# A change to a kernel

A Trainium2 kernel in raw Bass. Each change is traced through the code before it is run; then its result is given, and at the end why.

## The inputs

The reference program's inputs, by name, type and shape:

~~~text
L0_attn_a_x: float32 [8, 512, 512]
L0_attn_a_W_x: float32 [160, 512]
L0_attn_a_W_dt: float32 [512, 128]
L0_attn_a_b_dt: float32 [512]
L0_attn_a_A_log: float32 [512, 16]
L0_attn_a_D_param: float32 [512]
L0_attn_b_Wq: float32 [512, 512]
L0_attn_b_bq: float32 [512]
L0_attn_b_Wk: float32 [128, 512]
L0_attn_b_bk: float32 [128]
L0_attn_b_Wv: float32 [128, 512]
L0_attn_b_bv: float32 [128]
L0_attn_b_Wo: float32 [512, 512]
L0_attn_b_bo: float32 [512]
L0_ffn_gate_w: float32 [64, 512]
L0_ffn_w_gate: float32 [64, 512, 352]
L0_ffn_w_up: float32 [64, 512, 352]
L0_ffn_w_down: float32 [64, 352, 512]
L0_ffn_sw_gate: float32 [512, 704]
L0_ffn_sw_up: float32 [512, 704]
L0_ffn_sw_down: float32 [704, 512]
~~~

## The kernel

This version passes the check below. Parts that the changes do not touch are left out, as marked.

~~~python
from contextlib import ExitStack
import numpy as np
import concourse.bass as bass
from concourse import mybir
FP32 = mybir.dt.float32
BF16 = mybir.dt.bfloat16
I32 = mybir.dt.int32
ALU = mybir.AluOpType
ACT = mybir.ActivationFunctionType
AXIS_X = mybir.AxisListType.X
P = 128
BATCH, SEQ, H = 8, 512, 512
T = BATCH * SEQ
NT = T // P
QT = SEQ // P
HC = H // P
NSTATE, DT_RANK = 16, 128
HEADS, KV_HEADS, HEAD = 16, 4, 32
KV = KV_HEADS * HEAD
REP = HEADS // KV_HEADS
# ... lines 21 to 33 left out
NG = 2
Y_BANKS, DA_BANKS, S_BANKS = (0, 1), (2, 3, 4), [5, 6, 7]
# ... lines 36 to 40 left out
SC = (SHARED + P - 1) // P
LAST_S = SHARED - (SC - 1) * P
OUT = 3
# ... lines 44 to 49 left out
NXA, NSC = 3, 6
DIRECT = (6, 5)
RING_W, RING_X, RING_Y = (5, 4), (3, 2), (4, 2)
BESIDE_SCAN = 7
class Signal:
    def __init__(self, prog, name, keys, by=1, shared=False):
        self.shared = shared
        self.sem = prog.ctx.enter_context(prog.nc.semaphore(name))
        self.name, self.by, self.keys, self.sent = name, by, list(keys), 0
# ... lines 59 to 61 left out
    def up(self, *key):
        assert self.shared or self.keys[self.sent:self.sent + 1] == [key], (self.name, key, self.sent)
        self.sent += 1
        return self.sem, self.by
class Ring:
# ... lines 67 to 69 left out
        self.made = Signal(prog, name + "_made", products)
# ... lines 71 to 77 left out
    def before(self, *key):
        i = self.index[key] - len(self.banks)
        return self.products[i] if i >= 0 else None
class Queue:
    def __init__(self, engine):
        self.engine, self.past = engine, {}
    def wait_ge(self, signal, *key):
        value = signal.value[key]
        if self.past.get(signal.name, 0) < value:
            self.past[signal.name] = value
            self.engine.wait_ge(signal.sem, value)
    def wait_bank(self, ring, *key):
        before = ring.before(*key)
        if before is not None:
            self.wait_ge(ring.taken(*before), *before)
# ... lines 93 to 162 left out
def scan_plan():
    plan = [("x_in", 0), ("scan_w",)]
    for step in prepare_steps(0):
# ... lines 166 to 168 left out
    coming, beside = iter(()), iter(())
# ... lines 170 to 178 left out
    for k in range(NSTEP + 2):
        if k + 1 < NSTEP:
            plan += [("feed", k + 1)]
        if k < NSTEP:
            b, c, g = step_of(k)
            plan += [("scan", k), ("weigh_c", k)]
            if c % 2 == 0 and k // 2 + NBC - 1 < NSTEP // 2 and k > 0:
                plan += [("bc_in", k // 2 + NBC - 1)]
            if k % STEPS == 8 and b + 1 < BATCH:
                coming = prepare_steps(b + 1)
        if k >= 2:
            b0, c0, g0 = step_of(k - 2)
            if g0 == GROUPS - 1:
                plan += [("x1", b0, c0)]
                if c0 == HC - 1 and b0 < BESIDE_SCAN:
                    while begun or (b0 >= 2 and ("hid", 0, b0 - 2, SC - 1) not in plan):
                        piece = next(pieces)
# ... lines 196 to 198 left out
        if 0 < k <= NSTEP:
            plan += next(coming, [])
            more = next(beside, None)
            if more is not None:
                plan += more
                if more[-1][0] == "xn_out" and b + 1 < BATCH:
# ... lines 205 to 207 left out
            elif k * 5 % 9 < 5:
                piece = next(pieces, [])
# ... lines 210 to 212 left out
    while begun:
        piece = next(pieces)
# ... lines 215 to 218 left out
def unit_list(m, done):
    begun = set(done)
    units = []
    for q in range(BATCH):
# ... lines 223 to 230 left out
def rest_plan(m, fronted, done, early):
    nw, nx = RING_W[m], RING_X[m]
    ahead = nw - 2
    plan = [("route_w", m)]
    plan += [("xt_in", m, q) for q in range(fronted, min(fronted + 2, BATCH))]
# ... lines 236 to 243 left out
    def spend(n):
        out = []
        while n > 0 and units and quad_of(units[-1]) in ready:
            out += units.pop()
            n -= 1
        return out
    def front(q):
        for step in front_steps(m, q):
            yield step
        ready.add(q)
        if q + 2 < BATCH:
            yield [("xt_in", m, q + 2)]
    fronts = list(range(fronted, BATCH))
    if fronted == 0:
        fronts = fronts[1:]
        for step in front(0):
            plan += step
    for q in range(BATCH):
        coming = list(front(fronts[q])) if q < len(fronts) else []
        plan += [("route0", m, q)]
        for step in coming[:3]:
            plan += step
        plan += spend(early[0])
        plan += [("route1", m, q)]
        for step in coming[3:]:
            plan += step
# ... lines 270 to 281 left out
    for p in range(NPAIR + 1):
# ... lines 283 to 289 left out
        if p < NPAIR:
            plan += [("flip", m, p)]
            if p + 1 < NPAIR:
                plan += [("xturn", m, p + 1)]
            plan += spend(len(units) - left * (NPAIR - 1 - p) // NPAIR)
            if p + 1 + nx < NPAIR:
                plan += [("gather", m, p + 1 + nx)]
        if p > 0:
# ... lines 298 to 348 stand in the diff
        self.signals = []
        base = ctx.enter_context(nc.sbuf_tensor("arena", [P, ARENA], FP32))
        self.bank = [ctx.enter_context(nc.psum_tensor(f"bank{i}", [P, BANK], FP32)) for i in range(8)]
        scan, done = scan_plan()
        first = rest_plan(0, BESIDE_SCAN, done, (1, 0, 1))
        second = rest_plan(1, 0, [], (3, 3, 1))
        stages = [scan, first, attention_plan(), second]
        self.plan = [("constants",)]
        for i, stage in enumerate(stages):
            self.plan += stage + [("barrier", i)]
        self.memory(Arena(base))
        self.semaphores(stages)
    def memory(self, sb):
# ... lines 362 to 365 left out
        self.turned = [sb.cut([HC, BANK]) for _ in range(2)]
        self.ff_xnT = [{q: self.turned[q % 2] for q in range(BESIDE_SCAN)}, {}]
        after = sb.at
        self.scan_memory(sb)
        sb.at = after
        self.ff_xnT[0][BATCH - 1] = sb.cut([HC, BANK])
# ... lines 372 to 376 left out
        for q in range(BATCH):
# ... lines 378 to 381 left out
    def feed_forward(self, sb, m, nlogits):
# ... lines 383 to 387 left out
        f["logits"] = [sb.cut([QT, E]) for _ in range(nlogits)]
# ... lines 389 to 392 left out
        f["so"] = [sb.cut([H]) for _ in range(OUT)]
        f["ids"] = sb.cut([NT], I32)
        f["work"] = self.norm_work(sb)
    def scan_memory(self, sb):
# ... lines 397 to 401 left out
        self.xin = [sb.cut([QT, H]) for _ in range(2)]
        self.s_xn = sb.cut([QT, H])
        self.s_xnT = [sb.cut([HC, SEQ]) for _ in range(2)]
        self.dt = [sb.cut([HC, SEQ]) for _ in range(2)]
        self.dtx = [sb.cut([HC, SEQ]) for _ in range(2)]
        self.dtr = sb.cut([SEQ])
        self.bcs = sb.cut([SEQ])
        self.bc = [sb.cut([2, NG, SEQ]) for _ in range(NBC)]
        self.hb = [sb.cut([NG, SEQ]) for _ in range(HB)]
        self.s_work = self.norm_work(sb)
    def rest_memory(self, sb, m):
# ... lines 413 to 416 left out
        f["xe"] = [sb.cut([ROW]) for _ in range(RING_X[m])]
        f["ye"] = [f["spare"]] + [sb.cut([H]) for _ in range(RING_Y[m] - 1)]
        def weights():
            return sb.cut([HC, INTER]), sb.cut([HC, INTER]), sb.cut([IC, H])
        f["ring"] = [weights() for _ in range(RING_W[m] - 2)]
        region = sb.at
        f["xt"] = [sb.cut([QT, H]) for _ in range(2)]
        f["xn"] = sb.cut([QT, H])
        f["score"] = [sb.cut([QT, E + 2]) for _ in range(2)]
        f["marked"] = sb.cut([QT, E + 2])
        f["mask"] = [sb.cut([QT, E]) for _ in range(2)]
        f["less"], f["sum"], f["inv"] = (sb.cut([QT]) for _ in range(3))
        f["top"], f["six"] = (sb.cut([QT, 8]) for _ in range(2))
        f["rank"], f["code"], f["list"] = (sb.cut([SEQ]) for _ in range(3))
        f["slot"], f["empty"], f["tok"] = (sb.cut([CAP]) for _ in range(3))
# ... lines 432 to 434 left out
        f["ring"] += [weights() for _ in range(2)]
        f["xeT"] = [sb.cut([HC, PAIR]) for _ in range(2)]
        f["sg"], f["hid"] = sb.cut([INTER]), sb.cut([INTER])
        f["hT"] = [sb.cut([IC, PAIR]) for _ in range(2)]
    def attention_memory(self, sb):
        self.wq, self.wk, self.wv = sb.cut([HC, H]), sb.cut([HC, KV]), sb.cut([HC, KV])
        self.wo = sb.cut([HC, H])
# ... lines 442 to 444 left out
        self.xa = [sb.cut([QT, H]) for _ in range(NXA)]
        self.a_xn, self.a_xnT = sb.cut([QT, H]), sb.cut([HC, SEQ])
        self.qT = [sb.cut([REP, SEQ]) for _ in range(2)]
        self.kT = [sb.cut([SEQ]) for _ in range(2)]
        self.vv = [sb.cut([QT, KV]) for _ in range(2)]
        self.sc = [sb.cut([SEQ]) for _ in range(NSC)]
        self.pr = [sb.cut([KV_HEADS, COLS]) for _ in range(2)]
        self.prT = sb.cut([KV_HEADS, COLS])
        self.nb, self.den, self.rden = (sb.cut([2, KV_HEADS]) for _ in range(3))
        self.yT = sb.cut([REP, SEQ])
        self.a_work = self.norm_work(sb)
    def keys(self, *kinds, parts=None):
        found = [i[1:] for i in self.plan if i[0] in kinds]
        return found if parts is None else [(*k, p) for k in found for p in parts]
    def counter(self, name, *kinds, parts=None, by=1, where=None):
        keys = self.keys(*kinds, parts=parts)
        return Signal(self, name, [k for k in keys if where is None or where(*k)], by)
    def semaphores(self, stages):
        sig = self.counter
        made_by = {"turn": "turn", "bc": "bc", "dtr": "dtr", "dt": "dt", "gate": "gate", "sg": "sg", "su": "su",
                   "sd": "sd", "fold": "fold", "merge": "merge", "lists": "lists", "xturn": "xturn", "down": "down", "proj": "proj",
                   "values": "values", "pflip": "pflip", "weigh": "weigh", "wo": "wo"}
        taken_by = {"turned": ("turn", "act"), "bc_out": ("bc", "act"), "dtr_out": ("dtr", "act"),
# ... lines 468 to 475 stand in the diff
            products, takes = [], []
            for kind, *key in stage:
                if kind in made_by:
# ... lines 479 to 485 stand in the diff
            self.rings.append(Ring(self, f"ring{i}", banks[i], products, takes))
        self.stage_done = Signal(self, "stage_done", [(i, n) for i in range(4) for n in range(5)], shared=True)
        self.consts_set = Signal(self, "consts_set", [(i,) for i in range(2)])
        self.summed_up = sig("stats_made", "stats")
        self.varied = sig("varied", "stats")
        self.lifted = sig("var_lifted", "rstd")
        self.rooted = sig("rooted", "rstd", where=lambda n: self.applier(n) == "act")
# ... lines 493 to 499 stand in the diff
        self.bc_stored = sig("bc_stored", "bc_out", by=16)
        self.soft_exp, self.soft_ln = sig("soft_exp", "soft_exp"), sig("soft_ln", "soft_ln")
        self.dt_ready, self.dtx_ready = sig("dt_ready", "dt_sum"), sig("dtx_ready", "dtx")
        self.bc_in = [sig(f"bc_in{r}", "bc_in", by=16, where=lambda n, r=r: n % NBC == r) for r in range(NBC)]
        self.decayed, self.scanned = sig("decayed", "scan", parts=range(NG)), sig("scanned", "scan", parts=range(NG))
        self.fed = sig("fed", "feed")
        self.weighted = {"pool": sig("weighted_pool", "weigh_c"), "dve": sig("weighted_dve", "scan")}
        self.y_summed = sig("y_summed", "sum")
        self.x1_added = sig("x1_added", "x1")
        self.x1_stored = [sig(f"x1_stored{s}", "x1", by=16, where=lambda b, c, s=s: c == HC - 1 and b % 2 == s)
                          for s in range(2)]
        self.gate_w = sig("gate_w", "ff_w", by=16)
        self.shared_w = sig("shared_w", "ff_w", parts=range(4), by=16)
        self.xn_out = sig("xn_out", "xn_out", by=16)
        self.y_copied = sig("y_copied", "xn_out", by=16, where=lambda m, q: q >= DIRECT[m])
        self.xt_in = [sig(f"xt_in{s}", "xt_in", by=16, where=lambda m, q, s=s: q % 2 == s) for s in range(2)]
        self.so_in = [sig(f"so_in{s}", "fetch", by=16,
                          where=lambda m, q, t, s=s: q < DIRECT[m] and (q * QT + t) % OUT == s) for s in range(OUT)]
        self.so_stored = [sig(f"so_out{s}", "so", by=16,
                              where=lambda m, q, t, s=s: q < DIRECT[m] and (q * QT + t) % OUT == s)
# ... lines 520 to 525 left out
        self.route_set = sig("route_set", "route_w", parts=range(2))
        self.pads_out = sig("pads_out", "pads", parts=range(2), by=16)
        steps = ("max", "less", "inv", "score", "top", "six", "marked", "mask")
        self.routed = Signal(self, "routed", [(m, q, s) for m, q in self.keys("route0") for s in steps])
        self.score_exp = sig("score_exp", "route0")
        self.score_out = [sig(f"score_out{s}", "route1", by=16, where=lambda m, q, s=s: q % 2 == s) for s in range(2)]
# ... lines 532 to 534 left out
        self.xe_in = [sig(f"xe_in{s}", "gather", by=16, where=lambda m, p, s=s: p % RING_X[m] == s) for s in range(3)]
        self.up_in = [sig(f"up_in{r}", "w_up", parts=range(2), by=16,
                          where=lambda m, e, i, r=r: e % RING_W[m] == r) for r in range(5)]
        self.down_in = [sig(f"down_in{r}", "w_down", parts=range(2), by=16,
                            where=lambda m, e, i, r=r: e % RING_W[m] == r) for r in range(5)]
        self.gate_made, self.up_made = sig("gate_made", "up"), sig("up_made", "up")
        self.gated, self.hidden = sig("gated", "up"), sig("hidden", "up")
        self.flipped, self.hid_turned = sig("flipped", "flip"), sig("hid_turned", "flip")
        self.scaled = sig("scaled", "give", where=lambda m, k, half: half == 0)
        self.xa_in = [sig(f"xa_in{s}", "xa_in", by=16, where=lambda b, s=s: b % NXA == s) for s in range(NXA)]
        self.attn_w = sig("attn_w", "attn_w", parts=range(9), by=16)
        self.amask_set = sig("amask_set", "attn_w", parts=range(2))
        self.biased = sig("biased", "bias")
# ... lines 548 to 554 stand in the diff
            return self.xin[n[1] % 2], self.s_xn, self.s_work
        if n[0] == "A":
            return self.xa[n[1] % NXA], self.a_xn, self.a_work
        _, m, q = n
        if m == 0 and q < BESIDE_SCAN:
# ... lines 560 to 565 stand in the diff
    def ring_of(self, n):
        if n[0] == "S" or n[0] == "F" and n[1] == 0 and n[2] < BESIDE_SCAN:
            return self.rings[0]
        return self.rings[2 if n[0] == "A" else 1 if n[1] == 0 else 3]
    def turned_to(self, n, c):
        if n[0] == "S":
            return self.s_xnT[n[1] % 2][:, c, :]
        if n[0] == "A":
            return self.a_xnT[:, c, :]
        return self.ff_xnT[n[1]][n[2]][:, c, :]
    def ring_with(self, *key):
        return next(r for r in self.rings if key in r.index)
    def da_bank(self, k, n):
        return DA_BANKS[(k * NG + n) % len(DA_BANKS)]
    def norm_before(self, n):
        mine = [k for k, in self.keys("apply") if self.norm(k)[1] is self.norm(n)[1]]
        i = mine.index(n)
        return mine[i - 1] if i else None
def tensor_engine(p, eng):
    nc, bank, PE = p.nc, p.bank, Queue(eng)
    def constants():
        PE.wait_ge(p.consts_set, 1)
    def barrier(i):
        eng.drain().then_inc(*p.stage_done.up(i, 0))
        PE.wait_ge(p.stage_done, i, 4)
    def turn(n, c):
        ring = p.ring_of(n)
        out, xn = bank[ring.bank("turn", n, c)], p.norm(n)[1]
        PE.wait_bank(ring, "turn", n, c)
        PE.wait_ge(p.normed(n), n)
        for t in range(QT):
            chunk = xn[:, t, c * P:(c + 1) * P]
            if n[0] == "F":
                chunk = xn.rearrange("p t (m c) -> p t c m", c=HC)[:, t, c, :]
            i = nc.tensor.transpose(out[:, t * P:(t + 1) * P], chunk, p.ident)
        i.then_inc(*ring.made.up("turn", n, c))
    def project(b, key, cols, n):
        ring, s = p.rings[0], b % 2
        out = bank[ring.bank(*key)]
        PE.wait_bank(ring, *key)
        PE.wait_ge(ring.taken_by["act"], "turn", ("S", b), HC - 1)
        PE.wait_ge(p.scan_w, 3)
        for c in range(HC):
            i = nc.tensor.matmul(out[0:n, :], p.wx[:, c, cols], p.s_xnT[s][:, c, :], start=c == 0, stop=c == HC - 1)
        i.then_inc(*ring.made.up(*key))
    def bc(b):
        project(b, ("bc", b), slice(DT_RANK, DT_RANK + 2 * NSTATE), 2 * NSTATE)
    def dtr(b):
        project(b, ("dtr", b), slice(0, DT_RANK), DT_RANK)
# ... lines 615 to 620 left out
    def y_sum(k):
# ... lines 622 to 631 left out
        for n, by in enumerate(("pool", "dve")):
            PE.wait_ge(p.weighted[by], k)
# ... lines 634 to 637 left out
    def gate(m, q):
        f = ("F", m, q)
        ring = p.ring_of(f)
# ... lines 641 to 644 left out
        PE.wait_ge(ring.taken_by["act"], "turn", f, HC - 1)
# ... lines 646 to 650 left out
    def shared_gate(m, q, j):
        ring, f = p.ring_with("sg", m, q, j), p.ff[m]
        xnT = p.ff_xnT[m][q]
        turned = p.ring_of(("F", m, q))
        PE.wait_ge(p.shared_w, m, 3)
        PE.wait_ge(turned.taken_by["act"], "turn", ("F", m, q), HC - 1)
# ... lines 657 to 687 left out
        up = p.ring_with("su", m, q, SC - 1)
# ... lines 689 to 694 left out
    def fold(m, i):
# ... lines 696 to 698 left out
        PE.wait_ge(p.routed, m, 2 * i + 1, "mask")
        for h in range(2):
            for t in range(QT):
                x = nc.tensor.matmul(out[h * E:(h + 1) * E, t * P:(t + 1) * P], f["mask"][h][:, t, :], p.ident,
                                     start=True, stop=True)
# ... lines 704 to 736 left out
        for w, made in ((0, p.gate_made), (1, p.up_made)):
# ... lines 738 to 767 left out
    def attn_project(b, r):
        ring = p.rings[2]
        out = bank[ring.bank("proj", b, r)]
        PE.wait_bank(ring, "proj", b, r)
        PE.wait_ge(p.attn_w, 8)
        PE.wait_ge(ring.taken_by["act"], "turn", ("A", b), HC - 1)
# ... lines 774 to 776 left out
        i.then_inc(*ring.made.up("proj", b, r))
    def attn_values(b):
        ring = p.rings[2]
        out = bank[ring.bank("values", b)]
        PE.wait_bank(ring, "values", b)
# ... lines 782 to 785 left out
        i.then_inc(*ring.made.up("values", b))
    def score(k):
# ... lines 788 to 790 left out
        PE.wait_ge(p.rings[2].taken_by["dve"], "values", b)
        if k > 0:
            PE.wait_ge(p.masked, k - 1, KV_HEADS - 1)
# ... lines 794 to 797 left out
    def probs_flip(n, c, j):
        ring = p.rings[2]
        out = bank[ring.bank("pflip", n, c, j)]
        PE.wait_bank(ring, "pflip", n, c, j)
# ... lines 802 to 808 left out
        i.then_inc(*ring.made.up("pflip", n, c, j))
    def weigh(n):
        ring, b = p.rings[2], n // REP
        out = bank[ring.bank("weigh", n)]
        PE.wait_bank(ring, "weigh", n)
        PE.wait_ge(ring.taken_by["act"], "pflip", n, KV_HEADS - 1, 2)
        PE.wait_ge(ring.taken_by["dve"], "pflip", n, KV_HEADS - 1, 1)
# ... lines 816 to 820 left out
        i.then_inc(*ring.made.up("weigh", n))
    def attn_out(b, t):
        ring = p.rings[2]
        out = bank[ring.bank("wo", b, t)]
        PE.wait_ge(ring.taken_by["act"], "weigh", b * REP + REP - 1)
        PE.wait_bank(ring, "wo", b, t)
# ... lines 827 to 829 left out
        i.then_inc(*ring.made.up("wo", b, t))
    work = {"constants": constants, "barrier": barrier, "turn": turn, "bc": bc, "dtr": dtr, "dt": dt, "sum": y_sum,
# ... lines 832 to 835 left out
        if kind in work:
            work[kind](*key)
def vector_engine(p, eng):
    nc, bank, V = p.nc, p.bank, Queue(eng)
    def constants():
        V.wait_ge(p.consts_set, 1)
    def barrier(i):
        eng.drain().then_inc(*p.stage_done.up(i, 1))
        V.wait_ge(p.stage_done, i, 4)
    def stats(n):
        x, _, (st, mv, _, _) = p.norm(n)
        if n[0] == "S":
            V.wait_ge(p.x_in[n[1] % 2], n[1])
        elif n[0] == "A":
            V.wait_ge(p.xa_in[n[1] % NXA], n[1])
# ... lines 851 to 861 left out
    def apply(n):
        if p.applier(n) != "dve":
            return
        x, xn, (_, mv, rstd, _) = p.norm(n)
        before = p.norm_before(n)
        if before is not None:
            ring = p.ring_of(before)
            V.wait_ge(ring.made, "turn", before, HC - 1)
            if before[0] == "F":
                V.wait_ge(p.xn_out, before[1], before[2])
        V.wait_ge(p.rstd_made, n)
        for t in range(QT):
            i = nc.vector.tensor_scalar(xn[:, t, :], x[:, t, :], mv[:, t, 0:1], rstd[:, t:t + 1],
                                        ALU.subtract, ALU.mult)
        i.then_inc(*p.normed(n).up(n))
# ... lines 877 to 886 left out
    def scan(k):
# ... lines 888 to 891 left out
        for n in range(NG):
            V.wait_ge(p.decayed, k, n)
            nc.vector.tensor_tensor_scan(out=banks[n][:, :] if n else h[:, n, :], data0=banks[n][:, :], data1=h[:, n, :],
                                         initial=0.0, op0=ALU.mult, op1=ALU.add).then_inc(*p.scanned.up(k, n))
        V.wait_ge(p.bc_in[k // 2 % NBC], k // 2)
        V.wait_ge(p.scanned, k, NG - 1)
        nc.vector.tensor_tensor(out=h[:, NG - 1, :], in0=banks[NG - 1][:, :], in1=p.bc[k // 2 % NBC][:, 1, NG - 1, :],
                                op=ALU.mult).then_inc(*p.weighted["dve"].up(k))
# ... lines 900 to 905 left out
    def hidden(m, q, j):
# ... lines 907 to 914 left out
        nc.vector.tensor_tensor(out=f["shT"][rows, j, :], in0=f["ssg"][rows, :],
                                in1=bank[ring.bank("su", m, q, j)][rows, :],
                                op=ALU.mult).then_inc(*ring.taken_by["dve"].up("su", m, q, j))
# ... lines 918 to 935 left out
    def route0(m, q):
# ... lines 937 to 943 left out
        nc.vector.tensor_scalar(f["less"], f["less"], -1.0, None, ALU.mult).then_inc(*p.routed.up(m, q, "less"))
    def route1(m, q):
        f, s = p.ff[m], q % 2
        score, marked = f["score"][s], f["marked"]
# ... lines 948 to 951 left out
        nc.vector.tensor_tensor(out=own, in0=own, in1=over(f["inv"], 2, E),
                                op=ALU.mult).then_inc(*p.routed.up(m, q, "score"))
        V.wait_ge(p.routed, m, q, "score")
# ... lines 955 to 967 left out
        nc.vector.tensor_scalar(f["mask"][s], marked[:, :, 0:E], -2.0, None,
                                ALU.is_equal).then_inc(*p.routed.up(m, q, "mask"))
# ... lines 970 to 978 left out
    def fold(m, i):
        ring, f = p.rings[1 + 2 * m], p.ff[m]
        V.wait_ge(ring.made, "fold", m, i)
        nc.vector.scalar_tensor_tensor(out=f["code"], in0=f["rank"], scalar=float(-2 * SEQ * i),
                                       in1=bank[ring.bank("fold", m, i)][:, :], op0=ALU.add,
                                       op1=ALU.mult).then_inc(*ring.taken_by["dve"].up("fold", m, i))
        V.wait_ge(ring.taken_by["dve"], "fold", m, i)
        pick((m, i), f["code"], f["list"][:, i * CAP:(i + 1) * CAP])
    def merge(m):
        ring, f = p.rings[1 + 2 * m], p.ff[m]
        V.wait_ge(ring.made, "merge", m)
        nc.vector.tensor_copy(f["list"][0:E, NQP * CAP:], bank[ring.bank("merge", m)][0:E, 0:NQP * CAP]).then_inc(
# ... lines 991 to 993 left out
        pick((m,), f["list"][0:E, :], slot)
        V.wait_ge(p.picked, m, LAST_PICK)
        nc.vector.scalar_tensor_tensor(out=empty, in0=slot, scalar=0.0, in1=f["count"][0:E, :], op0=ALU.is_equal,
                                       op1=ALU.mult).then_inc(*p.slotted.up(m, 0))
        V.wait_ge(p.slotted, m, 0)
        nc.vector.tensor_tensor(out=tok, in0=empty, in1=slot, op=ALU.subtract).then_inc(*p.slotted.up(m, 1))
# ... lines 1000 to 1019 left out
    def expert_hidden(m, k):
# ... lines 1021 to 1025 left out
        nc.vector.tensor_tensor(out=f["hid"], in0=f["sg"], in1=bank[2][:, 0:INTER],
                                op=ALU.mult).then_inc(*p.hidden.up(m, k))
    def attn_w():
        V.wait_ge(p.amask_set, 1)
    def projected(b, r):
        ring = p.rings[2]
        V.wait_ge(ring.made, "proj", b, r)
        V.wait_ge(p.attn_w, 8)
        if b >= 2:
            V.wait_ge(ring.made, "weigh", (b - 1) * REP - 1)
        nc.vector.scalar_tensor_tensor(out=p.qT[b % 2][:, r, :] if r < REP else p.kT[b % 2],
                                       in0=bank[ring.bank("proj", b, r)][:, :],
                                       scalar=p.bq[:, r:r + 1] if r < REP else p.bk[:, 0:1], in1=p.rope,
                                       op0=ALU.add, op1=ALU.mult).then_inc(*ring.taken_by["dve"].up("proj", b, r))
    def valued(b):
        ring = p.rings[2]
        V.wait_ge(ring.made, "values", b)
        nc.vector.tensor_tensor(out=p.vv[b % 2],
                                in0=bank[ring.bank("values", b)][:, :].rearrange("p (t k) -> p t k", t=QT),
                                in1=over(p.bv, 1, QT), op=ALU.add).then_inc(*ring.taken_by["dve"].up("values", b))
    def masked(k, c):
        width = (QT - k % QT) * P
        i = k * KV_HEADS + c
        V.wait_ge(p.scored, k, c)
        if i >= NSC:
            V.wait_ge(p.exped, *divmod(i - NSC, KV_HEADS))
        nc.vector.tensor_tensor_reduce(out=p.sc[i % NSC][:, 0:width], in0=bank[c][:, 0:width],
                                       in1=p.amask[:, SEQ - width:], scale=-SCALE, scalar=3e38, op0=ALU.add,
                                       op1=ALU.min,
                                       accum_out=p.nb[:, k % 2, c:c + 1]).then_inc(*p.masked.up(k, c))
    def divide(k):
        V.wait_ge(p.exped, k, KV_HEADS - 1)
# ... lines 1058 to 1060 left out
    def probs_flipped(n, c, j):
# ... lines 1062 to 1064 left out
        V.wait_ge(ring.made, "pflip", n, c, j)
        if n > 0:
            V.wait_ge(ring.made, "weigh", n - 1)
        first, width = TURNED_AT[1], (QT - 1) * P
        nc.vector.tensor_copy(p.prT[:, c, first:first + width],
                              bank[ring.bank("pflip", n, c, j)][:, 0:width]).then_inc(
                                  *ring.taken_by["dve"].up("pflip", n, c, j))
    def x3(b, t):
        ring, x = p.rings[2], p.xa[b % NXA]
        V.wait_ge(p.biased, b)
        V.wait_ge(ring.made, "wo", b, t)
        nc.vector.tensor_tensor(out=x[:, t, :], in0=x[:, t, :], in1=bank[ring.bank("wo", b, t)][:, :],
                                op=ALU.add).then_inc(*ring.taken_by["dve"].up("wo", b, t))
    work = {"constants": constants, "barrier": barrier, "stats": stats, "apply": apply, "decay_w": decay_w,
# ... lines 1079 to 1085 stand in the diff
def scalar_engine(p, eng):
    nc, bank, A = p.nc, p.bank, Queue(eng)
    def constants():
        A.wait_ge(p.consts_set, 1)
    def barrier(i):
        eng.drain().then_inc(*p.stage_done.up(i, 2))
        A.wait_ge(p.stage_done, i, 4)
    def apply(n):
        if p.applier(n) != "act":
            return
        x, xn, (_, _, rstd, shift) = p.norm(n)
        before = p.norm_before(n)
        if before is not None:
            A.wait_ge(p.ring_of(before).made, "turn", before, HC - 1)
            if before[0] == "F":
                A.wait_ge(p.xn_out, before[1], before[2])
        A.wait_ge(p.rstd_made, n)
        for t in range(QT):
            i = nc.scalar.activation(xn[:, t, :], x[:, t, :], ACT.Identity, bias=shift[:, t:t + 1],
                                     scale=rstd[:, t:t + 1])
        i.then_inc(*p.normed(n).up(n))
    def turned(n, c):
        ring = p.ring_of(n)
        A.wait_ge(ring.made, "turn", n, c)
# ... lines 1110 to 1113 left out
        if n[0] == "A" and n[1] > 0:
            A.wait_ge(ring.made, "values", n[1] - 1)
        nc.scalar.copy(p.turned_to(n, c), bank[ring.bank("turn", n, c)][:, :]).then_inc(
            *ring.taken_by["act"].up("turn", n, c))
# ... lines 1118 to 1130 left out
    def dt_out(b, c):
# ... lines 1132 to 1137 left out
        nc.scalar.activation(p.dtx[s][:, c, :], out[:, :], ACT.Abs, bias=p.par[:, c, 0:1])
        nc.scalar.activation(p.dt[s][:, c, :], out[:, :], ACT.Relu,
                             bias=p.par[:, c, 0:1]).then_inc(*ring.taken_by["act"].up("dt", b, c))
    def soft_exp(b, h):
        soft = halves(p.dtx[b % 2], h)
        A.wait_ge(p.rings[0].taken_by["act"], "dt", b, HC - 1)
        nc.scalar.activation(soft, soft, ACT.Exp, scale=-1.0).then_inc(*p.soft_exp.up(b, h))
    def soft_ln(b, h):
        soft = halves(p.dtx[b % 2], h)
        A.wait_ge(p.soft_exp, b, 1)
        nc.scalar.activation(soft, soft, ACT.Ln, bias=1.0).then_inc(*p.soft_ln.up(b, h))
# ... lines 1149 to 1151 left out
    def decay(k):
# ... lines 1153 to 1155 left out
        for n in range(NG):
            before, last = divmod(k * NG + n - len(DA_BANKS), NG)
            if before >= 0 and last:
                A.wait_ge(p.weighted["dve"], before)
            elif before >= 0:
                A.wait_ge(p.scanned, before, last)
# ... lines 1162 to 1164 left out
    def logit(m, q):
        f = p.ff[m]
        ring, n = p.ring_of(("F", m, q)), len(f["logits"])
# ... lines 1168 to 1172 left out
    def silu(m, q, j):
# ... lines 1174 to 1176 left out
        if (q, j) != (0, 0):
            before = ("su", m, q, j - 1) if j else ("su", m, q - 1, SC - 1)
            A.wait_ge(p.ring_with(*before).taken_by["dve"], *before)
        nc.scalar.activation(f["ssg"][P - n:, :], bank[ring.bank("sg", m, q, j)][0:n, :],
                             ACT.Silu).then_inc(*ring.taken_by["act"].up("sg", m, q, j))
    def route0(m, q):
# ... lines 1183 to 1186 left out
        for t in range(QT):
            i = nc.scalar.activation(f["score"][s][:, t, 0:E], f["logits"][q % len(f["logits"])][:, t, :], ACT.Exp,
                                     bias=f["less"][:, t:t + 1], accum_out=f["sum"][:, t:t + 1])
# ... lines 1190 to 1208 left out
            A.wait_ge(p.added, ("give", m, *divmod(e - ny, 2)))
        i = nc.scalar.activation(f["ye"][e % ny][0:CAP, :], bank[ring.bank("down", m, k)][mine, :], ACT.Copy,
                                 scale=f["wts"][mine, k:k + 1])
        if half:
            i.then_inc(*ring.taken_by["act"].up("down", m, k))
        else:
            i.then_inc(*p.scaled.up(m, k, half))
    def exped(k, c):
        n, t = k // QT, QT - 1 - k % QT
        width, i = (t + 1) * P, k * KV_HEADS + c
        A.wait_ge(p.masked, k, c)
        if n >= 2:
            A.wait_ge(p.rings[2].made, "pflip", n - 2, c, 2)
        if k >= 2:
            A.wait_ge(p.divided, k - 2)
        nc.scalar.activation(p.pr[n % 2][:, c, OFFSET[t]:OFFSET[t] + width], p.sc[i % NSC][:, 0:width], ACT.Exp,
                             scale=-1.0, bias=p.nb[:, k % 2, c:c + 1],
                             accum_out=p.den[:, k % 2, c:c + 1]).then_inc(*p.exped.up(k, c))
    def probs_flipped(n, c, j):
        if j == 1:
            return
        ring = p.rings[2]
        A.wait_ge(ring.made, "pflip", n, c, j)
        if n > 0:
            A.wait_ge(ring.made, "weigh", n - 1)
        first, width = TURNED_AT[FLIPS[j][0]], sum((QT - kb) * P for kb in FLIPS[j])
        nc.scalar.copy(p.prT[:, c, first:first + width], bank[ring.bank("pflip", n, c, j)][:, 0:width]).then_inc(
            *ring.taken_by["act"].up("pflip", n, c, j))
    def weighed(n):
        ring = p.rings[2]
        A.wait_ge(ring.made, "weigh", n)
        if n >= REP:
            A.wait_ge(ring.made, "wo", n // REP - 1, QT - 1)
        nc.scalar.copy(p.yT[:, n % REP, :], bank[ring.bank("weigh", n)][:, :]).then_inc(
            *ring.taken_by["act"].up("weigh", n))
# ... lines 1244 to 1250 stand in the diff
def pool_engine(p, eng):
    nc, G = p.nc, Queue(eng)
    def constants():
        nc.gpsimd.memset(p.half, -0.5)
        nc.gpsimd.memset(p.ident, 0.0).then_inc(*p.consts_set.up(0))
        G.wait_ge(p.consts_set, 0)
        nc.gpsimd.affine_select(out=p.ident, in_=p.ident, compare_op=ALU.not_equal, fill=1.0, base=0,
                                pattern=[[-1, P]], channel_multiplier=1).then_inc(*p.consts_set.up(1))
        G.wait_ge(p.consts_set, 1)
    def barrier(i):
        if p.adds and i in (1, 3):
            mine = [k for k in p.adds if k[1] == i // 2]
            G.wait_ge(p.added, mine[-1])
        eng.drain().then_inc(*p.stage_done.up(i, 3))
        G.wait_ge(p.stage_done, i, 4)
    def rstd(n):
        _, _, (_, mv, out, shift) = p.norm(n)
        G.wait_ge(p.varied, n)
        if p.applier(n) == "act":
            nc.gpsimd.tensor_scalar(shift, mv[:, :, 0], -1.0, None, ALU.mult)
        nc.gpsimd.tensor_scalar(out, mv[:, :, 1], EPS, None, ALU.add).then_inc(*p.lifted.up(n))
        G.wait_ge(p.lifted, n)
        i = nc.gpsimd.tensor_tensor(out=out, in0=out, in1=p.half[:, 0:QT], op=ALU.pow)
        if p.applier(n) == "act":
            i.then_inc(*p.rooted.up(n))
# ... lines 1276 to 1281 stand in the diff
        nc.gpsimd.tensor_tensor(out=halves(p.dtx[s], h), in0=halves(p.dt[s], h), in1=halves(p.s_xnT[s], h),
                                op=ALU.mult).then_inc(*p.dtx_ready.up(b, h))
    def feed(k):
        b, c, g = step_of(k)
        G.wait_ge(p.dtx_ready, b, 1)
        G.wait_ge(p.bc_in[k // 2 % NBC], k // 2)
        if k >= HB:
            G.wait_ge(p.y_summed, k - HB)
        nc.gpsimd.tensor_tensor(out=p.hb[k % HB], in0=over(p.dtx[b % 2][:, c, :], 1, NG), in1=p.bc[k // 2 % NBC][:, 0],
                                op=ALU.mult).then_inc(*p.fed.up(k))
    def weigh_c(k):
        h = p.hb[k % HB][:, 0, :]
        G.wait_ge(p.scanned, k, 0)
        nc.gpsimd.tensor_tensor(out=h, in0=h, in1=p.bc[k // 2 % NBC][:, 1, 0, :], op=ALU.mult).then_inc(
            *p.weighted["pool"].up(k))
    def route_w(m):
        f = p.ff[m]
        for tile in f["score"]:
# ... lines 1300 to 1307 left out
        G.wait_ge(p.route_set, m, 0)
        nc.gpsimd.iota(f["rank"][E:2 * E, :], pattern=[[-1, SEQ]], base=T - SEQ, channel_multiplier=0,
                       allow_small_or_imprecise_dtypes=True).then_inc(*p.route_set.up(m, 1))
        G.wait_ge(p.route_set, m, 1)
    def add_rows(key, m, rows, ids):
        i = p.add_order[key]
        if i > 0:
            G.wait_ge(p.added, p.adds[i - 1])
# ... lines 1316 to 1319 left out
    def shared_sum(m, q, t):
# ... lines 1321 to 1323 left out
        G.wait_ge(ring.taken_by["dve"], "sd", m, q, t)
        G.wait_ge(p.y_copied, m, q)
        add_rows(("so", m, q, t), m, f["so"][i % OUT], f["ids"][:, i:i + 1])
    def turnover(m):
        f = p.ff[m]
        G.wait_ge(p.rings[1 + 2 * m].taken_by["dve"], "lists", m)
        G.wait_ge(p.pads_out, m, 1)
        G.wait_ge(p.xn_out, m, BATCH - 1)
        for s in range(2):
            G.wait_ge(p.score_out[s], m, BATCH - 2 + s)
        if DIRECT[m] < BATCH:
            G.wait_ge(p.y_copied, m, BATCH - 1)
        for s in range(OUT):
            mine = [k for k in p.so_stored[s].keys if k[0] == m]
            G.wait_ge(p.so_stored[s], *mine[-1])
    def gather(m, k):
        f, s = p.ff[m], k % RING_X[m]
        if k >= RING_X[m]:
            G.wait_ge(p.rings[1 + 2 * m].taken_by["dve"], "xturn", m, k - RING_X[m])
        nc.gpsimd.indirect_dma_start(
            out=f["xe"][s], out_offset=None, in_=p.d["xn"][:, :],
            in_offset=bass.IndirectOffsetOnAxis(ap=f["tok2"][:, k:k + 1], axis=0), bounds_check=T + CAP - 1,
            oob_is_err=True).then_inc(*p.xe_in[s].up(m, k))
    def give(m, k, half):
        e, f = 2 * k + half, p.ff[m]
        if half:
            G.wait_ge(p.rings[1 + 2 * m].taken_by["act"], "down", m, k)
        else:
            G.wait_ge(p.scaled, m, k, half)
        add_rows(("give", m, k, half), m, f["ye"][e % RING_Y[m]][0:CAP, :], f["tok1"][0:CAP, e:e + 1])
    def attn_w():
        nc.gpsimd.memset(p.amask, 0.0).then_inc(*p.amask_set.up(0))
        G.wait_ge(p.amask_set, 0)
        nc.gpsimd.affine_select(out=p.amask[:, SEQ - P:], in_=p.amask[:, SEQ - P:], compare_op=ALU.is_ge, fill=NEG,
                                base=0, pattern=[[-1, P]], channel_multiplier=1).then_inc(*p.amask_set.up(1))
    def bias(b):
        x = p.xa[b % NXA]
        G.wait_ge(p.normed(("A", b)), ("A", b))
        G.wait_ge(p.attn_w, 8)
        nc.gpsimd.tensor_tensor(out=x, in0=x, in1=over(p.bo, 1, QT), op=ALU.add).then_inc(*p.biased.up(b))
    def divide(k):
        n, t = k // QT, QT - 1 - k % QT
        width = (t + 1) * P
        own = p.pr[n % 2][:, :, OFFSET[t]:OFFSET[t] + width]
# ... lines 1368 to 1374 stand in the diff
        if kind in work:
            work[kind](*key)
def sync_engine(p, eng):
    nc, d, SP = p.nc, p.d, Queue(eng)
    x_v = d["x"].rearrange("(n p) h -> p n h", p=P)
    x1_v = d["x1"].rearrange("(n p) h -> p n h", p=P)
    x3_v = d["x3"].rearrange("(n p) h -> p n h", p=P)
    xn_v = d["xn"][0:T, 0:H].rearrange("(n p) h -> p n h", p=P)
    score_v = d["xn"][0:T, H:].rearrange("(n p) e -> p n e", p=P)
    y_v = [d[n][0:T, :].rearrange("(n p) h -> p n h", p=P) for n in ("y", "out")]
    before = [x1_v, x3_v]
    def tokens(view, b):
        return view[:, b * QT:(b + 1) * QT, :]
    def constants():
        SP.wait_ge(p.consts_set, 1)
    def barrier(i):
        if i == 0:
            for s in range(2):
                SP.wait_ge(p.x1_stored[s], BATCH - 2 + s, HC - 1)
            SP.wait_ge(p.xn_out, 0, BESIDE_SCAN - 1)
        if i in (1, 3):
# ... lines 1396 to 1399 left out
            SP.wait_ge(p.xn_out, m, BATCH - 1)
            SP.wait_ge(p.pads_out, m, 1)
            if DIRECT[m] < BATCH:
                SP.wait_ge(p.y_copied, m, BATCH - 1)
            SP.wait_ge(p.added, [k for k in p.adds if k[1] == m][-1])
        if i == 2:
            for b in range(BATCH - NXA, BATCH):
                SP.wait_ge(p.x3_stored[b % NXA], b, QT - 1)
        eng.drain().then_inc(*p.stage_done.up(i, 4))
        SP.wait_ge(p.stage_done, i, 4)
    def x_in(b):
        s = b % 2
        if b >= 2:
            SP.wait_ge(p.x1_stored[s], b - 2, HC - 1)
            if b - 2 < BESIDE_SCAN:
                SP.wait_ge(p.normed(("F", 0, b - 2)), ("F", 0, b - 2))
# ... lines 1416 to 1448 left out
    def xn_out(m, q):
        x, xn, _ = p.norm(("F", m, q))
# ... lines 1451 to 1456 left out
        SP.wait_ge(p.normed(("F", m, q)), ("F", m, q))
        nc.sync.dma_start(tokens(xn_v, q), xn).then_inc(*p.xn_out.up(m, q))
    def fetch(m, q, t):
# ... lines 1460 to 1467 left out
        nc.sync.dma_start(p.ff[m]["so"][s], d["x3" if m else "x1"][i * P:(i + 1) * P, :]).then_inc(
# ... lines 1469 to 1476 left out
    def xt_in(m, q):
        s = q % 2
        if q >= 2 and (m, q - 2) in p.xt_in[s].value:
            SP.wait_ge(p.normed(("F", m, q - 2)), ("F", m, q - 2))
            if q - 2 >= DIRECT[m]:
                SP.wait_ge(p.y_copied, m, q - 2)
        nc.sync.dma_start(p.ff[m]["xt"][s], tokens(before[m], q)).then_inc(*p.xt_in[s].up(m, q))
    def pads(m):
        f = p.ff[m]
        SP.wait_ge(p.route_set, m, 1)
        nc.sync.dma_start(d["xn"][T:T + CAP, :], f["zero"][0:CAP, :]).then_inc(*p.pads_out.up(m, 0))
# ... lines 1488 to 1505 left out
    def route1(m, q):
        SP.wait_ge(p.routed, m, q, "score")
        nc.sync.dma_start(tokens(score_v, q), p.ff[m]["score"][q % 2][:, :, 0:E]).then_inc(*p.score_out[q % 2].up(m, q))
    def turnover(m):
        SP.wait_ge(p.rings[1 + 2 * m].taken_by["dve"], "lists", m)
        SP.wait_ge(p.pads_out, m, 1)
        SP.wait_ge(p.xn_out, m, BATCH - 1)
        for s in range(2):
            SP.wait_ge(p.score_out[s], m, BATCH - 2 + s)
        if DIRECT[m] < BATCH:
            SP.wait_ge(p.y_copied, m, BATCH - 1)
    def xa_in(b):
        if b >= NXA:
            SP.wait_ge(p.x3_stored[b % NXA], b - NXA, QT - 1)
        nc.sync.dma_start(p.xa[b % NXA], tokens(y_v[0], b)).then_inc(*p.xa_in[b % NXA].up(b))
    def attn_w():
        blocks = "(c p) n -> p c n"
        nc.sync.dma_start(p.wq, d["wqT"].rearrange(blocks, p=P)).then_inc(*p.attn_w.up(0))
        nc.sync.dma_start(p.wk, d["wkT"].rearrange(blocks, p=P)).then_inc(*p.attn_w.up(1))
        nc.sync.dma_start(p.wv, d["wvT"].rearrange(blocks, p=P)).then_inc(*p.attn_w.up(2))
        nc.sync.dma_start(p.wo, d["woT"].rearrange(blocks, p=P)).then_inc(*p.attn_w.up(3))
        nc.sync.dma_start(p.bq, d["bq"]).then_inc(*p.attn_w.up(4))
        nc.sync.dma_start(p.bk, d["bk"]).then_inc(*p.attn_w.up(5))
        nc.sync.dma_start(p.bv, d["bv"].partition_broadcast(P)).then_inc(*p.attn_w.up(6))
        nc.sync.dma_start(p.bo, d["bo"].partition_broadcast(P)).then_inc(*p.attn_w.up(7))
        nc.sync.dma_start(p.rope, d["rope"]).then_inc(*p.attn_w.up(8))
    def x3(b, t):
        if t == QT - 1:
            SP.wait_ge(p.rings[2].taken_by["dve"], "wo", b, t)
            nc.sync.dma_start(tokens(x3_v, b), p.xa[b % NXA]).then_inc(*p.x3_stored[b % NXA].up(b, t))
# ... lines 1536 to 1542 stand in the diff
def build(nc, dram):
    with ExitStack() as ctx:
        p = Program(nc, ctx, dram)
        block = ctx.enter_context(nc.Block())
        @block.tensor
        def _(eng):
            tensor_engine(p, eng)
        @block.vector
        def _(eng):
            vector_engine(p, eng)
        @block.scalar
        def _(eng):
            scalar_engine(p, eng)
        @block.gpsimd
        def _(eng):
            pool_engine(p, eng)
        @block.sync
        def _(eng):
            sync_engine(p, eng)
        for s in p.signals:
            assert s.sent == len(s.keys), (s.name, s.sent, len(s.keys))
# ... lines 1564 to 1587 left out
SCRATCH = {"bc": (BATCH, 2 * NSTATE, SEQ), "x1": (T, H), "x3": (T, H),
           "y": (T + CAP, H), "xn": (T + CAP, ROW)}
def declare(nc, arrays):
    dram = {n: nc.dram_tensor(f"in_{n}", a.shape, FP32, kind="ExternalInput").ap() for n, a in arrays.items()}
    for n, shape in SCRATCH.items():
        dram[n] = nc.dram_tensor(f"scratch_{n}", shape, FP32).ap()
    dram["out"] = nc.dram_tensor("out", (T + CAP, H), FP32, kind="ExternalOutput").ap()
    build(nc, dram)
def kernel(**inputs):
# ... lines 1597 to 1602 left out
    return r.results[0]["out"][0:T].reshape(BATCH, SEQ, H)
~~~

## The check

Each version is built for the chip and then run in the instruction-level simulator with its race detector on. The run must end, and the outputs must be finite and agree with the reference within bounds. A version can fail by a data race, a semaphore race, a deadlock, NaN or inf, wrong values, a read of memory that it has not written, or a refusal by the build. The simulator fills memory that was never written with NaN and refuses most reads of bytes that still belong to an earlier tile.

## Change 1, to the kernel above

~~~diff
--- before.py
+++ after.py
@@ -298,51 +298,57 @@
             plan += [("give", m, p - 1, 1)]
     assert not units
     return plan
+def project_steps(b):
+    a = ("A", b)
+    yield [("stats", a)], []
+    yield [("rstd", a)], []
+    yield [("apply", a), ("bias", b)], []
+    for c in range(HC):
+        yield [("turn", a, c)], [("turned", a, c)]
+    for r in range(REP + 1):
+        yield [("proj", b, r)], [("projected", b, r)]
+    yield [("values", b)], [("valued", b)]
+def out_steps(b):
+    for t in range(QT):
+        yield [("wo", b, t)], [("x3", b, t)]
 def attention_plan():
     plan = [("xa_in", 0), ("attn_w",)]
-    def project(b):
-        a = ("A", b)
-        yield [("stats", a)]
-        yield [("rstd", a)]
-        yield [("apply", a), ("bias", b)]
-        yield []
-        for c in range(HC):
-            yield [("turn", a, c)]
-            yield [("turned", a, c)]
-        for r in range(REP + 1):
-            yield [("proj", b, r)]
-            yield [("projected", b, r)]
-        yield [("values", b)]
-        yield [("valued", b)]
-    for step in project(0):
-        plan += step
-    quads = BATCH * REP
-    nsteps = quads * QT
-    coming = iter(())
-    lag = 5
-    for k in range(nsteps + lag + 1):
-        m = k - lag - 1
-        if m >= 0 and m % QT == QT - 1:
-            plan += [("weigh", m // QT)]
+    for makes, takes in project_steps(0):
+        plan += makes + takes
+    nsteps, lag = BATCH * REP * QT, 5
+    coming, outs, pending = iter(()), iter(()), []
+    for k in range(nsteps + lag + 2 + QT + 1):
         if k < nsteps:
-            b = k // (QT * REP)
+            plan += [("score", k)]
+            b = k // (REP * QT)
             if k % (REP * QT) == 1 and b + 1 < BATCH:
                 plan += [("xa_in", b + 1)]
-                coming = project(b + 1)
-        plan += next(coming, []) + next(coming, [])
+                coming = project_steps(b + 1)
+        plan += [i for i in pending if by_act(i)]
         if k < nsteps:
-            plan += [("score", k)]
-        flips = list(range(3)) if 0 <= k - lag < nsteps else []
-        for c in range(KV_HEADS):
-            if flips:
-                plan += [("pflip", (k - lag) // QT, (k - lag) % QT, flips.pop(0))]
-            if k < nsteps:
-                plan += [("mask", k, c)]
-            if c == 0 and 0 < k <= nsteps:
-                plan += [("divide", k - 1)]
-        if m >= 0 and m % (REP * QT) == REP * QT - 1:
-            plan += [("wo", m // (REP * QT), t) for t in range(QT)]
+            plan += [("mask", k, c) for c in range(KV_HEADS)]
+        if 0 < k <= nsteps:
+            plan += [("divide", k - 1)]
+        plan += [i for i in pending if not by_act(i)]
+        pending = []
+        m = k - lag
+        if m > 0 and m % QT == 0 and m <= nsteps:
+            n = m // QT - 1
+            plan += [("weigh", n)]
+            pending += [("weighed", n)]
+            if n % REP == REP - 1:
+                outs = out_steps(n // REP)
+        if 0 <= m < nsteps:
+            plan += [("pflip", m // QT, m % QT, j) for j in (0, 2, 1)]
+            pending += [("pcopy", m // QT, m % QT, j) for j in (0, 2, 1)]
+        for steps in (coming, outs):
+            makes, takes = next(steps, ([], []))
+            plan += makes
+            pending += takes
+    assert not pending
     return plan
+def by_act(item):
+    return item[0] in ("turned", "weighed") or item[0] == "pcopy" and item[3] != 1
 class Program:
     def __init__(self, nc, ctx, dram):
         self.nc, self.ctx, self.d = nc, ctx, dram
@@ -468,8 +474,8 @@
                     "dt_out": ("dt", "act"), "logit": ("gate", "act"), "silu": ("sg", "act"), "hid": ("su", "dve"),
                     "so": ("sd", "dve"), "fold": ("fold", "dve"), "merge": ("merge", "dve"), "lists": ("lists", "dve"),
                     "xturn": ("xturn", "dve"),
-                    "projected": ("proj", "dve"), "valued": ("values", "dve"), "weigh": ("weigh", "act"),
-                    "wo": ("wo", "dve")}
+                    "projected": ("proj", "dve"), "valued": ("values", "dve"), "weighed": ("weigh", "act"),
+                    "x3": ("wo", "dve")}
         banks = (S_BANKS, [0, 4, 5, 6, 7], [4, 5, 6, 7], [0, 4, 5, 6, 7])
         self.rings = []
         for i, stage in enumerate(stages):
@@ -479,7 +485,7 @@
                     products.append((made_by[kind], *key))
                 if kind in taken_by:
                     takes.append(((taken_by[kind][0], *key), taken_by[kind][1]))
-                elif kind == "pflip":
+                elif kind == "pcopy":
                     takes.append((("pflip", *key), "dve" if key[2] == 1 else "act"))
                 elif kind == "give" and key[2]:
                     takes.append((("down", *key[:2]), "act"))
@@ -493,7 +499,7 @@
         self.rstd_made = sig("rstd_made", "rstd")
         norms = [n for n, in self.keys("apply")]
         self.normed_by = {e: Signal(self, "normed_" + e, [(n,) for n in norms if self.applier(n) == e])
-                          for e in ("act", "dve")}
+                          for e in ("act", "dve", "pool")}
         self.x_in = [sig(f"x_in{s}", "x_in", by=16, where=lambda b, s=s: b % 2 == s) for s in range(2)]
         self.scan_w = sig("scan_w", "scan_w", parts=range(4), by=16)
         self.decay_exp, self.decay_set = sig("decay_exp", "decay_w"), sig("decay_set", "decay_w")
@@ -548,7 +554,7 @@
         self.scored = sig("scored", "score", parts=range(KV_HEADS))
         self.masked, self.exped = sig("masked", "mask"), sig("exped", "mask")
         self.inverted, self.divided = sig("inverted", "divide"), sig("divided", "divide")
-        self.x3_stored = [sig(f"x3_stored{s}", "wo", by=16, where=lambda b, t, s=s: t == QT - 1 and b % NXA == s)
+        self.x3_stored = [sig(f"x3_stored{s}", "x3", by=16, where=lambda b, t, s=s: t == QT - 1 and b % NXA == s)
                           for s in range(NXA)]
     def norm(self, n):
         if n[0] == "S":
@@ -560,6 +566,8 @@
             return self.xin[q % 2], self.s_xn, self.ff[0]["work"]
         return self.ff[m]["xt"][q % 2], self.ff[m]["xn"], self.ff[m]["work"]
     def applier(self, n):
+        if n[0] == "A":
+            return "pool"
         return "act" if n[0] == "S" or n[0] == "F" and n[1] == 0 and n[2] < BESIDE_SCAN else "dve"
     def normed(self, n):
         return self.normed_by[self.applier(n)]
@@ -1079,7 +1087,7 @@
             "dt_sum": dt_sum, "scan": scan, "x1": x1, "hid": hidden, "so": shared_out,
             "route0": route0, "route1": route1, "fold": fold, "merge": merge, "lists": lists,
             "xturn": x_turned, "up": expert_hidden, "attn_w": attn_w, "projected": projected, "valued": valued,
-            "mask": masked, "divide": divide, "pflip": probs_flipped, "wo": x3}
+            "mask": masked, "divide": divide, "pcopy": probs_flipped, "x3": x3}
     for kind, *key in p.plan:
         if kind in work:
             work[kind](*key)
@@ -1244,7 +1252,7 @@
     work = {"constants": constants, "barrier": barrier, "apply": apply, "turned": turned, "bc_out": bc_out, "dtr_out": dtr_out,
             "dt_out": dt_out, "soft_exp": soft_exp, "soft_ln": soft_ln, "decay_w": decay_w, "scan": decay,
             "logit": logit, "silu": silu, "route0": route0, "up": expert_gate, "flip": flipped, "give": give,
-            "mask": exped, "pflip": probs_flipped, "weigh": weighed}
+            "mask": exped, "pcopy": probs_flipped, "weighed": weighed}
     for kind, *key in p.plan:
         if kind in work:
             work[kind](*key)
@@ -1276,6 +1284,18 @@
             G.wait_ge(p.rooted, n)
             i = nc.gpsimd.tensor_tensor(out=shift, in0=shift, in1=out, op=ALU.mult)
         i.then_inc(*p.rstd_made.up(n))
+    def apply(n):
+        if p.applier(n) != "pool":
+            return
+        x, xn, (_, mv, rstd, _) = p.norm(n)
+        before = p.norm_before(n)
+        if before is not None:
+            G.wait_ge(p.ring_of(before).made, "turn", before, HC - 1)
+        G.wait_ge(p.rstd_made, n)
+        for t in range(QT):
+            i = nc.gpsimd.tensor_scalar(xn[:, t, :], x[:, t, :], mv[:, t, 0:1], rstd[:, t:t + 1],
+                                        ALU.subtract, ALU.mult)
+        i.then_inc(*p.normed(n).up(n))
     def dtx(b, h):
         s = b % 2
         G.wait_ge(p.dt_ready, b, h)
@@ -1368,7 +1388,7 @@
         G.wait_ge(p.inverted, k)
         nc.gpsimd.tensor_tensor(out=own, in0=own, in1=over(p.rden[:, k % 2, :], 2, width),
                                 op=ALU.mult).then_inc(*p.divided.up(k))
-    work = {"constants": constants, "barrier": barrier, "rstd": rstd, "dtx": dtx, "feed": feed, "weigh_c": weigh_c, "route_w": route_w,
+    work = {"constants": constants, "barrier": barrier, "rstd": rstd, "apply": apply, "dtx": dtx, "feed": feed, "weigh_c": weigh_c, "route_w": route_w,
             "so": shared_sum, "turnover": turnover, "gather": gather, "give": give,
             "attn_w": attn_w, "bias": bias, "divide": divide}
     for kind, *key in p.plan:
@@ -1536,7 +1556,7 @@
     work = {"constants": constants, "barrier": barrier, "x_in": x_in, "scan_w": scan_w, "ff_w": ff_w,
             "bc_out": bc_out, "bc_in": bc_in, "x1": x1, "xn_out": xn_out, "fetch": fetch, "so": so, "xt_in": xt_in,
             "pads": pads, "w_up": w_up, "w_down": w_down, "route1": route1, "turnover": turnover, "xa_in": xa_in,
-            "attn_w": attn_w, "wo": x3}
+            "attn_w": attn_w, "x3": x3}
     for kind, *key in p.plan:
         if kind in work:
             work[kind](*key)
~~~

### Trace

1. Hunks in order.
 - Plan: `attention_plan` is rewritten around `project_steps` and `out_steps`. In the loop, each ring product's reader goes through `pending` into the next iteration. ACT readers come before the masks and DVE readers after `divide`. The flips become `for j in (0, 2, 1)`.
 - Takers: ring takes are renamed `weighed`, `x3`, `pcopy` (stage ring 2, banks 4 to 7).
 - Signals: `normed_by` gains "pool"; `x3_stored` is keyed on `x3`.
 - `applier`: "A" norms move to "pool".
 - Work tables of DVE, ACT and SP take the new names.
 - Pool gains `apply` (reads xa, mv, rstd; writes a_xn) and its table entry.

2. Plan positions. nsteps = 8*4*4 = 128, lag = 5. One iteration k reads: score(k), ACT pending, mask(k,0..3), divide(k-1), DVE pending, weigh if due, pflip(m//4, m%4, 0/2/1) with m = k-5, then projection and output products.
 k=0: score 0 and its masks. k=5: pflip(0,0,0), (0,0,2), (0,0,1). k=8: pflip(0,3,·). k=9: weigh(0), then pflip(1,0,·).
 Last: m=128 at k=133 gives weigh(31) and wo(7,0). wo(7,3) falls at 136 and its x3 at 137. The loop runs to 139, so `assert not pending` holds.

3. Is each projection finished before its scores? For batch 1, `coming` starts at k=1: stats 1, rstd 2, apply 3, turns 4 to 7, projs 8 to 12, values 13, valued 14. Score(16) waits for `"values", b`, which is two iterations earlier. `("turned", a, 3)` is flushed at k=8 before proj 0. The middle batches repeat this every 16 steps.

4. Can wo hang? At k=21 the PE issues weigh(3), pflip(4,0,·), by m=16, a turn, then wo(0,0), which waits `taken_by["act"], "weigh", b * REP + REP - 1`. ACT's next item after exped(21,3) is weighed(3), first in the pending list, and its product was issued before wo. Bank reuse is four products back: among weigh, p0, p2, p1, turn, wo, the turn needs weigh's taker and wo needs p0's. Both come early on ACT with no need of wo, so no cycle forms.

5. Pool `apply`. The operands are SBUF with [P,1] fp32 scalars mv and rstd, and no PSUM. It waits `rstd_made` and, for a_xn reuse, `"turn", before, HC - 1`. Its readers, the turns, wait `p.normed(n)`, which is now the pool signal. `bias` writes x in place after `G.wait_ge(p.normed(("A", b)), ("A", b))`, a real completion wait. The rest of `stats` (lines 851 to 861) is left out, but mv of batch b is read before the turns, and DVE's projected(b) waits for proj made, which follows those turns. Stats(b+1) stands later on DVE, hence ordered.

6. prT reuse: pcopy(n,0,·) waits `"weigh", n - 1`. For n=1, pflip(1,0) is at k=9 and its pcopy at k=10, with weigh(0) at k=9. weigh(n) waits both `"pflip", n, KV_HEADS - 1, 2` on ACT and `..., 1` on DVE. Those are two separate counters, so the new flip order does no harm there.

7. pr reuse. Who holds back exped's overwrite of `p.pr[n % 2]`? The guard is `if n >= 2: A.wait_ge(p.rings[2].made, "pflip", n - 2, c, 2)`. The `made` counter takes its values from `products`, appended in plan order and asserted by `up`. With order 0, 2, 1 the value for j=2 is one below that for j=1. So the guard no longer covers j=1. Does anything else?

8. Take k=8 (n=2, t=3, pr[0]).
 - c=0: pflip(0,0,1) was issued at k=5, before score(8) on PE. exped(8,0) waits masked(8,0), which waits scored(8,0). The tensor page says matmuls complete in program order, so this one is ordered. For c=1 and c=2 (flips at k=6 and 7) the same chain works.
 - c=3: pflip(0,3,0), (0,3,2), (0,3,1) are issued at k=8 after score(8,3). masked(8,3) says nothing about them. ACT's other waits are `p.divided, k - 2`, i.e. divided(6), and the k=7 products in pending. Only made(0,3,2) remains.
 So PE may be in, or waiting before, pflip(0,3,1) when ACT starts exped(8,3).

9. Do the bytes overlap? exped(8,3) writes `p.pr[0][:, 3, OFFSET[3]:OFFSET[3] + 512]`, the whole row for t=3. The body of `probs_flip` (802 to 808) is left out, but the j=1 taker copies `width = (QT - 1) * P` to `TURNED_AT[1]`: key block 1 for query tiles 1, 2 and 3. Its source for t=3 is therefore columns 128 to 255 of that row, inside the write. It is a write after read with no order between PE and ACT. If the bank wait delays pflip(0,3,1), new probabilities could even be transposed.

10. Does the guard itself hang, since mask(8,3) stands before pflip(0,3,2)? PE needs score(8), masked(7,3), old divided values and ring takers. The DVE takers of k=7 follow masked(8,3) and divide(7), neither of which needs exped(8,3): masked(8,3), i=35, waits exped item 29 = (7,1). ACT takers stand before the masks. No cycle. For k=12, 16 and on to 124 the same position recurs, so the unordered pair repeats per quad.

11. Remaining names: SP's x3 acts only at t=3 and waits the DVE "wo" take; xa_in(b+1) waits x3_stored three batches back. Sent counts match the keys.

12. Weighing: the build should go through and no hang is seen. The unordered pair, PE reading pr for pflip(n-2,3,1) and ACT writing it in exped(4n,3), exists on every schedule from k=8, and a race detector should report it before outputs are compared. Wrong values are only a possible consequence. Forecast: data race.

Verdict before the run: it fails with a data race (chance of passing: 6 in 100).

### Result

The version failed with a data race.

~~~text
RaceCondition: Single-core race (core 0)
READ(arena) without proper synchronization with prior op WRITE(arena) which is Activation instruction #1015, but this READ is only synchronized with Activation instructions through #1010.
Prior Instruction I-19280 : ACT Activation wait:S[ring2_made]>=25 out=[dt.float32@arena_set+31000:[[52928, 128], [1, 512]], dt.float32@arena_set+41763:[[52928, 128], [1, 1]]] in=[dt.float32@arena_set+25880:[[52928, 128], [1, 512]], dt.float32@arena_set+41755:[[52928, 128], [1, 1]], -1, 0] func=ActivationFunctionType.Exp  update:S[exped]++1
Current Instruction I-5488 :  PE Matmult out=[dt.float32@bank5_set+256:[[512, 128], [1, 128]]] in=[dt.float32@arena_set:[[52928, 128], [1, 128]], dt.float32@arena_set+31128:[[52928, 128], [1, 128]]] start_tensor_calc=True stop_tensor_calc=True is_transpose=True tile_size=(128, 128) tile_position=(0, 0)  update:S[ring2_made]++1
~~~

## Trying a fix

Steps 7 to 9 found this. The write at 31000 is exped(8,3); its ring2_made>=25 is pflip(0,3,2). The PE read at 31128 is pflip(0,3,1), count 26. Since change 1 flips j in order 0, 2, 1, the guard must name j=1; this keeps the new flip order.

~~~diff
--- before.py
+++ after.py
@@ -1227,5 +1227,5 @@
         A.wait_ge(p.masked, k, c)
         if n >= 2:
-            A.wait_ge(p.rings[2].made, "pflip", n - 2, c, 2)
+            A.wait_ge(p.rings[2].made, "pflip", n - 2, c, 1)
         if k >= 2:
             A.wait_ge(p.divided, k - 2)
~~~

The wait rises to 26 for exped(8,3), so all three flips of a row finish before it is overwritten, in every quad. The new risk is a cycle: pflip(0,3,1) needs the bank of pflip(0,2,1), taken on DVE after masked(8,3) and divide(7). Neither needs exped(8,3), and ACT takers of the previous iteration precede the masks, so none closes. No count changes. A fault hidden behind this one, chiefly around Pool's apply, is the remaining doubt. Chance of passing: 88 in 100.

The patched version passed the check.

The run confirms that the raised wait removes the reported race and that no cycle or second fault shows in the simulator; the patched version was not run on a chip. It cures the fault. It gives up only the overlap of `exped(4n,3)` with the last flip that reads the same row, which was the fault itself, and keeps the order 0, 2, 1. The printed code shows no other place to mend.

## Why change 1 failed

A wait for a count covers only the products issued up to the one it names. The passing kernel was protected by its flip order 0, 1, 2, in which j=2 was the last flip of the row. With the last flip named again, earlier ones are covered too, because matmuls start and complete in program order (the Trainium skill, TensorE page). Engines synchronize only through semaphores, so a chip could transpose the new quad's probabilities; not run.

The trace in hindsight. The forecast of the trace was right, and steps 7 to 9 decided it: the value for j=2 is one below that for j=1, only c=3 at k=8 is uncovered, and columns 128 to 255 overlap the write.

Step 9 rested on the left-out body of `probs_flip` and inferred the source from the copy's `width = (QT - 1) * P`; the message settles that. The step named write after read first, then the case in which new probabilities are read; the message shows the latter order. Step 5 rested partly on the left-out lines of `stats`. The patched version, with one line changed, settles for the simulator the doubts over hangs, Pool `apply` and prT in steps 4, 5, 6 and 10.

To carry over. When a change reorders the products counted by one semaphore, recheck each wait that names one product as the last of its group: its value covers only what is issued up to it.
